# A change to a kernel

A Trainium2 kernel in raw Bass. Each change is traced through the code before it is run; then its result is given, and at the end why.

## The inputs

From the reference program:

~~~python
kernel_name = 'mk_adj_resnorm_d2_adj_r2_2d7a57'
~~~

The reference program's inputs, by name, type and shape:

~~~text
x: float32 [128, 64, 512]
adj: float32 [64, 64]
L0_gnn_bias: float32 [512]
L1_gnn_W_lang: float32 [512, 512]
L1_gnn_W_grav: float32 [512, 512]
L1_gnn_W_V: float32 [512, 512]
L1_gnn_W_O: float32 [512, 512]
L1_gnn_gate_logit: float32 []
L1_gnn_log_sigma: float32 []
~~~

## The kernel

This version passes the check below. Parts that the changes do not touch are left out, as marked.

~~~python
from contextlib import ExitStack
import concourse.bass as bass
# ... lines 3 to 9 stand in the diff
P = 128
EPS_LN = 1e-5
EPS_DEG = 1e-8
# ... lines 13 to 18 stand in the diff
        self.half, self.parity = half, parity
    def next(self):
        return Group(self.half + self.parity, 1 - self.parity)
    def prev(self):
        return Group(self.half - 1 + self.parity, 1 - self.parity)
    def count(self, per_group, n):
        return self.half * (2 * per_group) + (per_group * self.parity + n)
def resnorm_graph_kernel(nc, x, adj, bias, w_lang, w_grav, w_v, w_o, gate, log_sigma, out):
    B, N, D = x.shape
    DC = D // P
    GB = 8
    PAIRS = GB * N // P
# ... lines 31 to 41 stand in the diff
        def sb(name, shape, dt=F32):
            return ctx.enter_context(nc.sbuf_tensor(name, shape, dt))
        def bank(name):
            return ctx.enter_context(nc.psum_tensor(name, [P, 512], F32))
# ... lines 46 to 53 stand in the diff
        h_lo = sb("h_lo", [P, PAIRS, D], F16)
        ht_hi = [sb(f"ht_hi{i}", [P, DC, ROWS], F16) for i in range(2)]
        ht_lo = [sb(f"ht_lo{i}", [P, DC, ROWS], F16) for i in range(2)]
# ... lines 57 to 72 left out
        stats1 = sb("stats1", [P, PAIRS, 6])
        mv1 = sb("mv1", [P, PAIRS, 2])
        ve1 = sb("ve1", [P, PAIRS])
        rstd1 = sb("rstd1", [P, PAIRS])
# ... lines 77 to 96 left out
        square = [t[:, :, :, :, :].bitcast(F32).rearrange("p c b s n -> p (c b s n)") for t in (p_hi, p_lo)]
# ... lines 98 to 102 left out
        ones = sb("ones", [P, P])
        w_spread = sb("w_spread", [P, P])
        eye2 = sb("eye2", [P, N])
        eye_g = sb("eye_g", [P, N])
# ... lines 107 to 115 stand in the diff
        gate_b = sb("gate_b", [P, 1])
# ... lines 117 to 124 left out
        minus_half = sb("minus_half", [P, GB])
        eps_ln = sb("eps_ln", [P, PAIRS])
        ssq = sb("ssq", [P, 2 + DC])
        ssq_all = sb("ssq_all", [P, 3])
        rnorm = sb("rnorm", [P, 3])
# ... lines 130 to 137 left out
        front = [bank(f"front{i}") for i in range(2)]
        proj = [bank(f"proj{i}") for i in range(3)]
        ps_t = bank("ps_t")
        ps_v = bank("ps_v")
        ps_k = bank("ps_k")
# ... lines 143 to 150 left out
        x_loaded = [sem(f"x{i}_loaded") for i in range(2)]
        pool_const = sem("pool_const")
        dve_const = sem("dve_const")
# ... lines 154 to 163 left out
        norm_copied = sem("norm_copied")
        norm_pow = sem("norm_pow")
        scale_ready = sem("scale_ready")
        factors_ready = sem("factors_ready")
        mask_turned = sem("mask_turned")
# ... lines 169 to 174 stand in the diff
        y_ready = sem("y_ready")
        stats1_ready = sem("stats1_ready")
        mv1_ready = sem("mv1_ready")
        ve1_ready = sem("ve1_ready")
        rstd1_ready = sem("rstd1_ready")
        h_ready = sem("h_ready")
# ... lines 181 to 207 left out
        kt_done = sem("kt_done")
        kthi_ready = sem("kthi_ready")
# ... lines 210 to 225 left out
        def over_batches(square_, lo=0, hi=P):
            return square_[lo:hi, :].unsqueeze(1).to_broadcast([hi - lo, GB, N])
        L, GR = slice(0, N), slice(N, P)
        block = ctx.enter_context(nc.Block())
# ... lines 230 to 242 stand in the diff
            def transposes(g):
# ... lines 244 to 283 left out
            for p in range(PAIRS):
                if p < 3:
                    sp.wait_ge(out_ready, g_last_out + p + 1)
                else:
                    sp.wait_ge(out_ready_dve, 1)
# ... lines 289 to 324 stand in the diff
                    if first:
# ... lines 326 to 333 left out
                passes = [(k, a, b) for k in range(c, DC)
                          for a, b in ((l_hi, ht_hi), (l_hi, ht_lo), (l_lo, ht_hi))]
# ... lines 336 to 341 stand in the diff
            def values(g, p, first=False):
# ... lines 343 to 347 left out
                passes = [(k, a, b) for k in range(DC)
# ... lines 349 to 357 left out
            def gram(g, first):
# ... lines 359 to 364 left out
                for b in range(GB):
                    for n, (c, a, t) in enumerate(passes):
                        mm = pe.matmul(ps_t[:, b * N:(b + 1) * N],
                                       a[:, c, b, :, :].rearrange("p s n -> p (s n)"),
                                       t[g.parity][:, c, b * N:(b + 1) * N],
# ... lines 370 to 385 stand in the diff
                                   eye_g[:, :], start=False, stop=True, skip_group_check=True)
                mm.then_inc(sym_done, 1)
            def last_kernel_t(g):
                pe.wait_ge(ks_ready, g.count(1, 1))
                for b in (0, 2, 1, 3, 4, 6, 5, 7):
                    p, q = b // 4 * 2 + b % 2, b // 2 % 2
                    mm = pe.matmul(ps_v[q * N:(q + 1) * N, p * N:(p + 1) * N],
                                   ks_sb[:, b * N:(b + 1) * N], eye2[:, :], start=True, stop=True)
                mm.then_inc(kt_done, 1)
            def kernel_t(g):
                pe.wait_ge(kslo_ready, g.count(1, 1))
                for n, part in enumerate((ks_hi, ks_lo)):
                    for b in (0, 2, 1, 3, 4, 6, 5, 7):
                        p, q = b // 4 * 2 + b % 2, b // 2 % 2
                        mm = pe.matmul(ps_v[q * N:(q + 1) * N, p * N:(p + 1) * N],
                                       part[:, b * N:(b + 1) * N], eye2_16[:, :],
                                       start=(n == 0 and b in (0, 2)), stop=(n == 1), skip_group_check=True)
                mm.then_inc(kt_done, 1)
# ... lines 404 to 427 left out
            def back(g):
                last_kernel_t(g)
                pe.wait_ge(ktlo_ready, g.count(1, 1))
# ... lines 431 to 464 stand in the diff
                    values(g, 0, first)
                    values(g, 1)
                elif has_next:
# ... lines 468 to 470 left out
# ... lines 471 to 485 stand in the diff
                    last_residual(g, 2)
            def gram_of(s):
                for e in range(DC):
                    pe.wait_ge(w_rows_loaded[s][e], 16)
                    for k in range(DC):
                        mm = pe.matmul(weight_bank[k][:, 0:(k + 1) * P], w_raw[s][:, e, k * P:(k + 1) * P],
                                       w_raw[s][:, e, 0:(k + 1) * P], start=(e == 0), stop=(e == DC - 1))
                        if e == DC - 1:
                            mm.then_inc(gw_done, 1)
            pe.wait_ge(dve_const, 1)
# ... lines 496 to 505 stand in the diff
                    pe.wait_ge(wot_copied, c - 1)
                else:
                    pe.wait_ge(y_ready, c + 3)
                for e in range(DC):
                    mm = pe.transpose(front[c % 2][:, e * P:(e + 1) * P],
# ... lines 511 to 516 left out
            for k in range(DC):
                pe.wait_ge(g_copied, k + 1)
                for v in range(DC):
                    mm = pe.matmul(weight_bank[k][:, :], w_raw["v"][:, v, k * P:(k + 1) * P],
                                   wo_t[:, v, :], start=(v == 0), stop=(v == DC - 1))
                mm.then_inc(gw_done, 1)
# ... lines 523 to 535 stand in the diff
                act.activation(h_hi[:, p, :], h[g.parity][:, p, :], ACT.Copy).then_inc(hhi_ready, 1)
            def p_high(g, j, first):
                if j == 0 and not first:
                    act.wait_ge(gram_done, g.prev().count(1, 1))
                act.wait_ge(proj_done, g.count(12, j + 1))
                act.activation(p_hi[:, j % 4, :, j // 4, :], by_batch(proj[j % 3]),
                               ACT.Copy).then_inc(phi_ready, 1)
            def u_high(g, p):
                act.wait_ge(proj_done, g.count(12, 9 + p))
                act.activation(u_hi[:, p, :], proj[(8 + p) % 3][:, :], ACT.Copy).then_inc(uhi_ready, 1)
# ... lines 546 to 561 left out
            def kt_high(g):
                act.wait_ge(kt_done, g.count(1, 1))
                act.activation(kt_hi[:, :, :], ps_v[:, 0:PAIRS * N].rearrange("p (a n) -> p a n", a=PAIRS),
                               ACT.Copy).then_inc(kthi_ready, 1)
# ... lines 566 to 570 left out
            def normalise(g, p):
                act.wait_ge(nmr2_ready, g.count(1, 1))
                act.activation(o[:, p, :], o[:, p, :], ACT.Identity, scale=rstd2[:, p:p + 1],
                               bias=nmr2[:, p:p + 1]).then_inc(out_ready, 1)
            def m_high(half):
                act.wait_ge(scale_ready, 3)
                ks = slice(2 * half, 2 * half + 2)
                act.activation(m_hi[:, ks, :], m_f32[:, ks, :], ACT.Copy, scale=up[:, 2:3]).then_inc(wt_hi, 1)
            def back(g):
# ... lines 580 to 634 stand in the diff
                    normalise(before, 1)
                    normalise(before, 2)
# ... lines 637 to 644 stand in the diff
                    act.activation(l_f32["lang"][:, blk(k, 0) * P:blk(k, k) * P], weight_bank[k][:, 0:k * P], ACT.Copy)
                act.activation(l_f32["lang"][:, blk(k, k) * P:(blk(k, k) + 1) * P],
                               weight_bank[k][:, k * P:(k + 1) * P], ACT.Copy, scale=0.5).then_inc(l_copied, 1)
# ... lines 648 to 653 stand in the diff
            for p in range(PAIRS):
                h_high(Group(0, 0), p)
            act.wait_ge(small_loaded, 32)
# ... lines 657 to 663 stand in the diff
            for s_n, s in enumerate(("lang", "grav")):
# ... lines 665 to 670 stand in the diff
                act.activation(square[0][:, k * D:(k + 1) * D], m_f32[:, k, :], ACT.Square,
                               accum_out=ssq[:, 2 + k:3 + k]).then_inc(sq_summed, 1)
            act.wait_ge(sq_summed, 2 + DC)
# ... lines 674 to 685 stand in the diff
            def norm_rows(g, p, readers=None):
                dve.wait_ge(rstd1_ready, g.count(1, 1))
                if readers:
                    dve.wait_ge(sum_ready, readers.count(4, p + 1))
                dve.tensor_scalar(h[g.parity][:, p, :], y[:, p, :], mv1[:, p, 0:1], rstd1[:, p:p + 1],
                                  ALU.subtract, ALU.mult).then_inc(h_ready, 1)
# ... lines 692 to 695 left out
            def u_low(g, p):
                dve.wait_ge(uhi_ready, g.count(4, p + 1))
                dve.tensor_tensor(u_lo[:, p, :], proj[(8 + p) % 3][:, :], u_hi[:, p, :],
                                  ALU.subtract).then_inc(ulo_ready, 1)
            def kt_low(g):
                dve.wait_ge(kthi_ready, g.count(1, 1))
                dve.tensor_tensor(kt_lo[:, :, :], ps_v[:, 0:PAIRS * N].rearrange("p (a n) -> p a n", a=PAIRS),
                                  kt_hi[:, :, :], ALU.subtract).then_inc(ktlo_ready, 1)
            def p_low(g, j):
                dve.wait_ge(phi_ready, g.count(8, j + 1))
                dve.tensor_tensor(p_lo[:, j % 4, :, j // 4, :], by_batch(proj[j % 3]),
                                  p_hi[:, j % 4, :, j // 4, :], ALU.subtract).then_inc(plo_ready, 1)
# ... lines 708 to 713 left out
            def shifted(g):
                dve.tensor_tensor(by_batch(r_sb, N, P), by_batch(t_sb, N, P), over_columns(diag, N, P),
                                  ALU.subtract).then_inc(shifted_ready, 1)
# ... lines 717 to 737 left out
            def clamped_sums(g):
                dve.wait_ge(deg_ready, g.count(5, 2))
                dve.tensor_scalar(degm[:, :], degr[:, :], EPS_DEG, None, ALU.max).then_inc(deg_ready, 1)
# ... lines 741 to 759 left out
            def out_stats(g, p):
                dve.wait_ge(sum_ready, g.count(4, p + 1))
                dve.bn_stats(stats2[:, p, :], o[:, p, :]).then_inc(stats2_ready, 1)
            def out_moments(g):
                dve.wait_ge(stats2_ready, g.count(4, 4))
                dve.tensor_scalar(hold[:, :], stats2[:, 0, 0:1], 1.0, None, ALU.mult)
                for p in range(PAIRS):
                    dve.bn_aggr(mv2[:, p, :], stats2[:, p, :]).then_inc(mv2_ready, 1)
# ... lines 768 to 794 left out
            def back(g):
# ... lines 796 to 828 left out
                dve.bn_stats(stats2[:, 3, :], o[:, 3, :]).then_inc(stats2_ready, 1)
                moments(1)
                shift(1)
# ... lines 832 to 906 stand in the diff
                    h_low(nxt, 1)
                if has_prev:
                    out_stats(before, 2)
                if has_next:
                    u_low(g, 0)
                else:
                    dve.wait_ge(t_ready, g.count(1, 1))
                    dve.tensor_tensor(by_batch(t_diag), by_batch(t_sb), over_batches(eye2),
# ... lines 915 to 946 stand in the diff
            dve.tensor_copy(eye_l[:, :], ident[:, 0:N]).then_inc(dve_const, 1)
            dve.tensor_copy(eye_g[:, :], ident[:, N:P]).then_inc(dve_const, 1)
            dve.tensor_copy(eye2_16[:, :], eye2[:, :])
            dve.memset(rr[:, :], 1.0).then_inc(dve_const, 1)
            dve.tensor_copy(w_spread[GR, N:P], eye2[GR, :])
# ... lines 952 to 964 stand in the diff
                h_low(g0, p)
# ... lines 966 to 981 left out
            def weight_low(s_n):
                s = ("lang", "grav")[s_n]
                dve.wait_ge(wt_hi, s_n + 1)
                dve.scalar_tensor_tensor(out=l_lo[s][:, :, :].rearrange("p a b -> p (a b)"), in0=l_f32[s][:, :],
# ... lines 986 to 996 stand in the diff
            dve.tensor_tensor(cexp[:, :], sexp[:, :], down[:, 1:2], ALU.mult).then_inc(factors_ready, 1)
            dve.tensor_scalar(eps_nsq[:, :], up[:, 0:1], EPS_NORM_SQ, TINY, ALU.mult, ALU.max).then_inc(factors_ready, 1)
            dve.wait_ge(factors_ready, 3)
            m_copy(1)
# ... lines 1001 to 1015 stand in the diff
                                   ALU.subtract).then_inc(xlo_ready, 1)
            def h_low(g, p):
# ... lines 1018 to 1025 stand in the diff
                pool.wait_ge(last_ready, 2)
                for half in range(2):
                    pairs = slice(2 * half, 2 * half + 2)
                    pool.wait_ge(mv2_ready, g.count(4, 2 * half + 2))
# ... lines 1030 to 1033 left out
            def t_diagonal(g):
                pool.wait_ge(t_ready, g.count(1, 1))
                pool.tensor_tensor(by_batch(t_diag), by_batch(t_sb), over_batches(eye2),
                                   ALU.mult).then_inc(tdiag_ready, 1)
# ... lines 1038 to 1044 stand in the diff
                before = g.prev() if has_prev else None
# ... lines 1046 to 1055 stand in the diff
                    h_low(nxt, 3)
                inverse_norm(g)
                if has_prev:
                    ln2(before)
                if has_split:
                    x_low(split, 2)
                    x_low(split, 3)
# ... lines 1063 to 1067 left out
            pool.tensor_copy(eye2[L, :], ident[L, 0:N]).then_inc(pool_const, 1)
            pool.wait_ge(pool_const, 3)
            pool.tensor_copy(eye2[GR, :], ident[GR, N:P]).then_inc(pool_const, 1)
# ... lines 1071 to 1084 stand in the diff
def kernel(**inputs):
# ... lines 1086 to 1099 left out
~~~

## The check

Each version is built for the chip and then run in the instruction-level simulator with its race detector on. The run must end, and the outputs must be finite and agree with the reference within bounds. A version can fail by a data race, a semaphore race, a deadlock, NaN or inf, wrong values, a read of memory that it has not written, or a refusal by the build. The simulator fills memory that was never written with NaN and refuses most reads of bytes that still belong to an earlier tile.

## Change 1, to the kernel above

~~~diff
--- before.py
+++ after.py
@@ -3,7 +3,7 @@
 from concourse import mybir
 F32 = mybir.dt.float32
 F16 = mybir.dt.float16
-F32R = mybir.dt.float32r
+BF16 = mybir.dt.bfloat16
 ALU = mybir.AluOpType
 ACT = mybir.ActivationFunctionType
 X_AXIS = mybir.AxisListType.X
@@ -13,6 +13,9 @@
 EPS_NORM_SQ = 1e-16
 TINY = 1e-30
 FP16_NORM = 2048.0
+X_NORM = 32768.0
+W_NORM = 32768.0
+X_TINY = 1e-20
 WARM_START = 5
 class Group:
     def __init__(self, half, parity):
@@ -31,11 +34,13 @@
     ROWS = GB * N
     G = B // GB
     NBLK = DC * (DC + 1) // 2
+    XN = PAIRS * N + N
+    MIXED = (0, 2, 1, 3)
     g_last_out = PAIRS * (G - 1)
     assert N == 64 and D == 512 and G % 2 == 0 and ROWS == 512
     def blk(k, c):
         return k * (k + 1) // 2 + c
-    x_dram = x.rearrange("(g p q) n d -> g (q n) p d", g=G, p=PAIRS, q=2)
+    x_dram = x.rearrange("(g q p) n d -> g q n p d", g=G, p=PAIRS, q=2)
     out_dram = out.rearrange("(g p q) n d -> g (q n) p d", g=G, p=PAIRS, q=2)
     ctx = ExitStack()
     with ctx:
@@ -46,8 +51,9 @@
         def sem(name):
             return ctx.enter_context(nc.semaphore(name))
         x_in = [sb(f"x_in{i}", [P, PAIRS, D]) for i in range(2)]
-        x_hi = sb("x_hi", [P, PAIRS, D], F32R)
-        x_lo = sb("x_lo", [P, PAIRS, D], F32R)
+        x_hi = sb("x_hi", [P, PAIRS, D], F16)
+        x_lo = sb("x_lo", [P, PAIRS, D], F16)
+        x_square = sb("x_square", [P, PAIRS, D], BF16)
         y = sb("y", [P, PAIRS, D])
         h = [sb(f"h{i}", [P, PAIRS, D]) for i in range(2)]
         h_hi = sb("h_hi", [P, PAIRS, D], F16)
@@ -107,9 +113,20 @@
         eye_l = sb("eye_l", [P, N])
         adj2 = sb("adj2", [P, N])
         adj_sq = sb("adj_sq", [P, N])
-        wmix = sb("wmix", [P, P])
-        wmix_hi = sb("wmix_hi", [P, P], F32R)
-        wmix_lo = sb("wmix_lo", [P, P], F32R)
+        wmix = sb("wmix", [P, N])
+        wmix_hi = sb("wmix_hi", [P, N], F16)
+        wmix_lo = sb("wmix_lo", [P, N], F16)
+        wmix_square = sb("wmix_square", [P, N])
+        wssq = sb("wssq", [P, 1])
+        wbase = sb("wbase", [P, 1])
+        wscale = sb("wscale", [P, 1])
+        ones16 = sb("ones16", [P, P], BF16)
+        xssq = sb("xssq", [P, PAIRS])
+        xsum = sb("xsum", [P, 1], BF16)
+        xbase = sb("xbase", [P, 1])
+        xscale = sb("xscale", [P, 1])
+        xback = sb("xback", [P, 1])
+        xinv = [sb(f"xinv{i}", [P, 1]) for i in range(2)]
         not_eye = sb("not_eye", [P, N])
         mask = sb("mask", [P, N])
         bias_b = sb("bias_b", [P, D])
@@ -169,6 +186,18 @@
         wt_hi = sem("wt_hi")
         wt_lo = sem("wt_lo")
         l0_done = sem("l0_done")
+        xssq_ready = sem("xssq_ready")
+        xsum_ready = sem("xsum_ready")
+        xnorm_done = sem("xnorm_done")
+        xbase_ready = sem("xbase_ready")
+        xscale_ready = sem("xscale_ready")
+        xback_ready = sem("xback_ready")
+        xinv_ready = sem("xinv_ready")
+        xscaled_ready = sem("xscaled_ready")
+        wssq_ready = sem("wssq_ready")
+        wnorm_done = sem("wnorm_done")
+        wbase_ready = sem("wbase_ready")
+        wscale_ready = sem("wscale_ready")
         xhi_ready = sem("xhi_ready")
         xlo_ready = sem("xlo_ready")
         wmix_ready = sem("wmix_ready")
@@ -230,13 +259,15 @@
         @block.sync
         def _(sp):
             def load(g):
-                sp.dma_start(x_in[g.parity][:, :, :], x_dram[g.half * 2 + g.parity]).then_inc(x_loaded[g.parity], 16)
+                for q in range(2):
+                    sp.dma_start(x_in[g.parity][q * N:(q + 1) * N, :, :],
+                                 x_dram[g.half * 2 + g.parity][q]).then_inc(x_loaded[g.parity], 16)
             def store(g):
                 sp.wait_ge(out_ready, g.count(4, 4))
                 sp.dma_start(out_dram[g.half * 2 + g.parity], o[:, :, :]).then_inc(o_moved, 16)
             def reload(g):
                 if g is groups[0]:
-                    sp.wait_ge(l0_done, 4)
+                    sp.wait_ge(l0_done, 2)
                 else:
                     sp.wait_ge(xlo_ready, g.prev().count(4, 4))
                 load(Group(g.half + 1, g.parity))
@@ -289,36 +320,37 @@
                 sp.dma_start(out_dram[2 * end.half + end.parity][:, p, :], o[:, p, :]).then_inc(o_moved, 16)
             sp.wait_ge(o_moved, 16 + 16 * (G - 1 + PAIRS))
         def run(engine, iteration, back):
-            iteration(Group(0, 0), has_prev=False, has_next=True, has_split=True)
+            iteration(Group(0, 0), has_prev=False, has_next=True, has_split=True, has_square=True)
             with engine.Fori(0, G // 2 - 2) as i:
-                iteration(Group(i, 1), has_prev=True, has_next=True, has_split=True)
-                iteration(Group(i + 1, 0), has_prev=True, has_next=True, has_split=True)
-            iteration(Group(G // 2 - 2, 1), has_prev=True, has_next=True, has_split=True)
-            iteration(Group(G // 2 - 1, 0), has_prev=True, has_next=True, has_split=False)
-            iteration(Group(G // 2 - 1, 1), has_prev=True, has_next=False, has_split=False)
+                iteration(Group(i, 1), has_prev=True, has_next=True, has_split=True, has_square=True)
+                iteration(Group(i + 1, 0), has_prev=True, has_next=True, has_split=True, has_square=True)
+            iteration(Group(G // 2 - 2, 1), has_prev=True, has_next=True, has_split=True, has_square=False)
+            iteration(Group(G // 2 - 1, 0), has_prev=True, has_next=True, has_split=False, has_square=False)
+            iteration(Group(G // 2 - 1, 1), has_prev=True, has_next=False, has_split=False, has_square=False)
             back(Group(G // 2 - 1, 1))
         @block.tensor
         def _(pe):
             def keep_warm(products):
                 for _ in range(products):
                     pe.matmul(ps_k[:, 0:P], ones[:, :], ones[:, :], start=True, stop=True)
-            def mix(g, p, first=False):
-                if p >= 2:
-                    pe.wait_ge(y_ready, g.count(4, p - 1))
-                if first:
-                    if p == 0:
-                        pe.wait_ge(x_loaded[0], 16)
-                    passes = ((wmix, x_in[0]),)
+            def mix_waits(g, a):
+                pe.wait_ge(xlo_ready, g.prev().count(4, 2 * a + 2))
+                if a == 0:
+                    pe.wait_ge(h_ready, g.prev().count(4, 4))
                 else:
-                    pe.wait_ge(xlo_ready, g.prev().count(4, p + 1))
-                    if p < 2:
-                        pe.wait_ge(h_ready, g.prev().count(4, 3 + p))
-                    passes = ((wmix_hi, x_hi), (wmix_lo, x_hi), (wmix_hi, x_lo))
+                    pe.wait_ge(y_ready, g.count(4, 2))
+            def mix(g, a, first=False):
+                passes = ((wmix, x_in[0]),) if first else ((wmix_hi, x_hi), (wmix_lo, x_hi), (wmix_hi, x_lo))
                 for n, (w, x_part) in enumerate(passes):
-                    mm = pe.matmul(front[p % 2][:, :], w[:, :], x_part[:, p, :],
-                                   start=(n == 0), stop=(n == len(passes) - 1))
+                    for q in range(2):
+                        half = slice(q * N, (q + 1) * N)
+                        for side in range(2):
+                            mm = pe.matmul(front[q][side * N:(side + 1) * N, :], w[half, :], x_part[half, 2 * a + side, :],
+                                           start=(n == 0), stop=(n == len(passes) - 1))
                 mm.then_inc(l0_done, 1)
-            def project(g, j, first, attended=None):
+            def x_norm(g):
+                pe.matmul(ps_v[:, XN:XN + 1], ones16[:, :], xsum[:, :], start=True, stop=True).then_inc(xnorm_done, 1)
+            def project(g, j, first, attended=None, mixed=None):
                 c, s = j % 4, ("lang", "grav")[j // 4]
                 if j == 0:
                     pe.wait_ge(ht_loaded[g.parity], g.half * 128 + 128)
@@ -336,6 +368,8 @@
                 for n, (k, a, b) in enumerate(passes):
                     if attended and n == len(passes) - 1:
                         attend_waits(*attended)
+                    if mixed and n == len(passes) - 1:
+                        mix_waits(mixed, 1)
                     mm = pe.matmul(proj[j % 3][:, :], a[s][:, blk(k, c), :], b[g.parity][:, k, :],
                                    start=(n == 0), stop=(n == len(passes) - 1))
                 mm.then_inc(proj_done, 1)
@@ -370,16 +404,20 @@
                                        start=(b == 0 and n == 0), stop=(n == len(passes) - 1),
                                        skip_group_check=True)
                 mm.then_inc(gram_done, 1)
-            def spread(g, first):
+            def spread(g, first, split):
+                if split:
+                    pe.wait_ge(xbase_ready, split.prev().count(1, 1))
                 pe.wait_ge(shifted_ready, g.count(1, 1))
                 pe.wait_ge(r_ready, g.count(1, 1))
                 if not first:
                     pe.wait_ge(ktlo_ready, g.prev().count(1, 1))
                 pe.matmul(ps_v[:, :], w_spread[:, :], r_sb[:, :],
                           start=True, stop=True, skip_group_check=True).then_inc(spread_done, 1)
-            def symmetrise(g):
+            def symmetrise(g, mixed=None):
                 pe.wait_ge(t_ready, g.count(1, 1))
                 for b in range(GB):
+                    if mixed and b == GB - 1:
+                        mix_waits(mixed, 0)
                     pe.matmul(ps_t[L, b * N:(b + 1) * N], t_sb[:, b * N:(b + 1) * N],
                               eye_l[:, :], start=False, stop=True, skip_group_check=True)
                     mm = pe.matmul(ps_v[GR, b * N:(b + 1) * N], r_sb[:, b * N:(b + 1) * N],
@@ -431,34 +469,38 @@
                 pe.wait_ge(ulo_ready, g.count(4, 4))
                 for a in range(2):
                     attend(g, a, last_ku_bank, on_residual=(0, 1, 2))
-            def iteration(g, has_prev, has_next, has_split):
+            def iteration(g, has_prev, has_next, has_split, has_square):
                 first = not has_prev
                 before = g.prev() if has_prev else None
                 nxt = g.next() if has_next else None
-                if has_next:
+                split = nxt.next() if has_split else None
+                if has_next:
+                    if first:
+                        mix_waits(nxt, 0)
                     mix(nxt, 0)
-                    mix(nxt, 1)
                 if first:
                     pe.wait_ge(sq_summed, 2 + DC)
                     pe.wait_ge(norm_copied, 1)
                     pe.matmul(ps_k[:, 2:2 + DC], ones[:, :], ssq[:, 2:2 + DC], start=True, stop=True).then_inc(norm_done, 1)
                 project(g, 0, first)
-                if has_next:
-                    mix(nxt, 2)
                 project(g, 1, first)
                 project(g, 2, first)
-                if has_next:
-                    mix(nxt, 3)
-                project(g, 3, first)
+                project(g, 3, first, mixed=nxt)
+                if has_next:
+                    mix(nxt, 1)
+                project(g, 4, first)
                 if has_prev:
                     kernel_t(before)
-                project(g, 4, first, (before, 0, nxt) if has_prev else None)
+                if has_split:
+                    if first:
+                        pe.wait_ge(xsum_ready, 2)
+                    x_norm(split)
+                project(g, 5, first, (before, 0, nxt) if has_prev else None)
                 if has_prev:
                     attend(before, 0, ku_bank)
-                project(g, 5, first, (before, 1, nxt) if has_prev else None)
+                project(g, 6, first, (before, 1, nxt) if has_prev else None)
                 if has_prev:
                     attend(before, 1, ku_bank)
-                project(g, 6, first)
                 project(g, 7, first)
                 if first:
                     gram(g, first)
@@ -471,15 +513,15 @@
                 if has_next:
                     values(g, 2)
                     values(g, 3)
-                    spread(g, first)
-                    symmetrise(g)
+                    spread(g, first, split)
+                    symmetrise(g, split)
                 else:
                     last_residual(g, 0)
                     last_residual(g, 1)
                     gram(g, first)
                     values(g, 0)
                     values(g, 1)
-                    spread(g, first)
+                    spread(g, first, None)
                     symmetrise(g)
                     values(g, 2)
                     values(g, 3)
@@ -496,10 +538,13 @@
             keep_warm(WARM_START)
             gram_of("lang")
             pe.wait_ge(dve_const, 7)
-            pe.wait_ge(wmix_ready, 2)
             pe.matmul(ps_v[L, 0:N], mask[:, :], eye_l[:, :], start=True, stop=True).then_inc(mask_turned, 1)
-            for p in range(PAIRS):
-                mix(Group(0, 0), p, first=True)
+            pe.wait_ge(x_loaded[0], 32)
+            mix(Group(0, 0), 0, first=True)
+            pe.wait_ge(wssq_ready, 1)
+            pe.matmul(ps_k[:, 8:9], ones[:, :], wssq[:, :], start=True, stop=True).then_inc(wnorm_done, 1)
+            pe.wait_ge(y_ready, 2)
+            mix(Group(0, 0), 1, first=True)
             pe.wait_ge(o_moved, 16)
             for c in range(DC):
                 if c >= 2:
@@ -523,13 +568,24 @@
                 if k == 0:
                     pe.wait_ge(sq_summed, 2)
                     pe.matmul(ps_k[:, 0:2], ones[:, :], ssq[:, 0:2], start=True, stop=True).then_inc(norm_done, 1)
+                    pe.wait_ge(xsum_ready, 1)
+                    x_norm(Group(0, 1))
             run(pe, iteration, back)
         @block.scalar
         def _(act):
-            def x_high(g, p, first=False):
-                act.wait_ge(x_loaded[g.parity], g.half * 16 + 16)
-                if not first:
-                    act.wait_ge(l0_done, g.prev().count(4, p + 1))
+            def x_squares(g, p, first=False):
+                act.wait_ge(x_loaded[g.parity], g.half * 32 + 32)
+                if p == 0 and not first:
+                    act.wait_ge(xsum_ready, g.prev().count(1, 0))
+                act.activation(x_square[:, p, :], x_in[g.parity][:, p, :], ACT.Square,
+                               accum_out=xssq[:, p:p + 1]).then_inc(xssq_ready, 1)
+            def x_scaled(g, p):
+                act.wait_ge(xscale_ready, g.prev().count(1, 1))
+                act.activation(x_in[g.parity][:, p, :], x_in[g.parity][:, p, :], ACT.Copy,
+                               scale=xscale[:, 0:1]).then_inc(xscaled_ready, 1)
+            def x_high(g, p):
+                act.wait_ge(l0_done, g.prev().count(2, p // 2 + 1))
+                act.wait_ge(xscaled_ready, g.prev().count(4, p + 1))
                 act.activation(x_hi[:, p, :], x_in[g.parity][:, p, :], ACT.Copy).then_inc(xhi_ready, 1)
             def h_high(g, p):
                 act.wait_ge(h_ready, g.count(4, p + 1))
@@ -580,55 +636,74 @@
                 kt_high(g)
                 for p in range(3):
                     last_normalise(g, p)
-            def iteration(g, has_prev, has_next, has_split):
+            def iteration(g, has_prev, has_next, has_split, has_square):
                 first = not has_prev
                 before = g.prev() if has_prev else None
                 nxt = g.next() if has_next else None
                 split = nxt.next() if has_split else None
+                square = split.next() if has_square else None
                 if first:
                     m_high(0)
                 p_high(g, 0, first)
                 if first:
+                    x_squares(split, 0)
                     m_high(1)
                 p_high(g, 1, first)
+                if first:
+                    x_squares(split, 1)
+                p_high(g, 2, first)
+                if first:
+                    x_squares(split, 2)
+                    x_squares(split, 3)
                 if has_prev:
                     ks_high(before)
-                p_high(g, 2, first)
+                p_high(g, 3, first)
+                if has_prev:
+                    kt_high(before)
+                p_high(g, 4, first)
+                p_high(g, 5, first)
+                if has_split:
+                    x_scaled(split, 0)
+                    x_scaled(split, 1)
+                p_high(g, 6, first)
+                p_high(g, 7, first)
                 if has_split:
                     x_high(split, 0)
-                if has_prev:
-                    kt_high(before)
-                p_high(g, 3, first)
-                p_high(g, 4, first)
-                if has_split:
                     x_high(split, 1)
-                p_high(g, 5, first)
-                p_high(g, 6, first)
-                p_high(g, 7, first)
                 if has_next:
                     h_high(nxt, 0)
                     h_high(nxt, 1)
+                    u_high(g, 0)
                     h_high(nxt, 2)
-                if has_split:
-                    x_high(split, 2)
                 t_copy(g, first)
                 if has_next:
                     h_high(nxt, 3)
-                u_high(g, 0)
-                u_high(g, 1)
-                if has_next:
+                    if has_split:
+                        x_scaled(split, 2)
+                    u_high(g, 1)
+                    if has_square:
+                        x_squares(square, 0)
+                        x_squares(square, 1)
                     u_high(g, 2)
-                    if has_prev:
-                        normalise(before, 0)
+                    if has_split:
+                        x_scaled(split, 3)
+                    if has_square:
+                        x_squares(square, 2)
+                    u_high(g, 3)
+                    if has_split:
+                        x_high(split, 2)
+                    if has_square:
+                        x_squares(square, 3)
                     rectify(g)
                     exponent(g, first)
                     if has_prev:
-                        normalise(before, 1)
-                    u_high(g, 3)
-                    if has_prev:
-                        normalise(before, 2)
-                        normalise(before, 3)
+                        for p in range(PAIRS):
+                            normalise(before, p)
+                    if has_split:
+                        x_high(split, 3)
                 else:
+                    u_high(g, 0)
+                    u_high(g, 1)
                     normalise(before, 0)
                     rectify(g)
                     exponent(g)
@@ -637,8 +712,6 @@
                     u_high(g, 2)
                     normalise(before, 3)
                     u_high(g, 3)
-                if has_split:
-                    x_high(split, 3)
             for k in range(DC):
                 act.wait_ge(gw_done, k + 1)
                 if k:
@@ -648,6 +721,8 @@
             act.wait_ge(l_copied, DC)
             act.activation(square[0][:, 0:NBLK * P], l_f32["lang"][:, :], ACT.Square,
                            accum_out=ssq[:, 0:1]).then_inc(sq_summed, 1)
+            act.wait_ge(wmix_ready, 1)
+            act.activation(wmix_square[:, :], wmix[:, :], ACT.Square, accum_out=wssq[:, 0:1]).then_inc(wssq_ready, 1)
             for c in range(DC):
                 act.wait_ge(wot_done, c + 1)
                 act.activation(wo_t[:, c, :], front[c % 2][:, :], ACT.Copy).then_inc(wot_copied, 1)
@@ -657,7 +732,7 @@
             act.activation(gexp[:, :], gate_b[:, :], ACT.Exp, scale=-1.0).then_inc(act_const, 1)
             act.activation(sexp[:, :], lsig_b[:, :], ACT.Exp, scale=-2.0).then_inc(act_const, 1)
             for p in range(PAIRS):
-                x_high(Group(0, 1), p, first=True)
+                x_squares(Group(0, 1), p, first=True)
             act.wait_ge(g_copied, DC)
             act.activation(square[1][:, 0:NBLK * P], l_f32["grav"][:, :], ACT.Square,
                            accum_out=ssq[:, 1:2]).then_inc(sq_summed, 1)
@@ -665,6 +740,9 @@
                 act.wait_ge(scale_ready, 1)
                 act.activation(l_hi[s][:, :, :].rearrange("p a b -> p (a b)"), l_f32[s][:, :], ACT.Copy,
                                scale=up[:, s_n:s_n + 1]).then_inc(wt_hi, 1)
+            for p in range(PAIRS):
+                x_scaled(Group(0, 1), p)
+                x_high(Group(0, 1), p)
             act.wait_ge(sq_summed, 2)
             for k in range(DC):
                 act.wait_ge(m_copied, k + 1)
@@ -674,12 +752,28 @@
             run(act, iteration, back)
         @block.vector
         def _(dve):
+            def first_bias(g, p):
+                dve.wait_ge(l0_done, g.count(2, p // 2 + 1))
+                dve.tensor_tensor(y[:, MIXED[p], :], front[p % 2][:, :], bias_b[:, :], ALU.add).then_inc(y_ready, 1)
             def add_bias(g, p):
-                dve.wait_ge(l0_done, g.count(4, p + 1))
-                dve.tensor_tensor(y[:, p, :], front[p % 2][:, :], bias_b[:, :], ALU.add).then_inc(y_ready, 1)
+                dve.wait_ge(xinv_ready, g.prev().count(1, 1))
+                dve.wait_ge(l0_done, g.count(2, p // 2 + 1))
+                dve.scalar_tensor_tensor(out=y[:, MIXED[p], :], in0=front[p % 2][:, :], scalar=xinv[g.parity][:, 0:1],
+                                         in1=bias_b[:, :], op0=ALU.mult, op1=ALU.add).then_inc(y_ready, 1)
+            def x_sum(g):
+                dve.wait_ge(xssq_ready, g.prev().count(4, 4))
+                with nc.allow_low_precision(reason="sets a scale only, which is divided out again"):
+                    dve.reduce_sum(xsum[:, :], xssq[:, :], X_AXIS).then_inc(xsum_ready, 1)
+            def x_base(g):
+                dve.wait_ge(xnorm_done, g.prev().count(1, 1))
+                dve.tensor_scalar(xbase[:, :], ps_v[:, XN:XN + 1], X_TINY, X_NORM ** -2,
+                                  ALU.max, ALU.mult).then_inc(xbase_ready, 1)
+            def x_inverse(g):
+                dve.wait_ge(xback_ready, g.prev().count(1, 1))
+                dve.reciprocal(xinv[g.parity][:, :], xback[:, :]).then_inc(xinv_ready, 1)
             def row_stats(g, p):
                 dve.wait_ge(y_ready, g.count(4, p + 1))
-                dve.bn_stats(stats1[:, p, :], y[:, p, :]).then_inc(stats1_ready, 1)
+                dve.bn_stats(stats1[:, MIXED[p], :], y[:, MIXED[p], :]).then_inc(stats1_ready, 1)
             def row_moments(g):
                 for p in range(PAIRS):
                     dve.bn_aggr(mv1[:, p, :], stats1[:, p, :]).then_inc(mv1_ready, 1)
@@ -832,75 +926,82 @@
                 dve.wait_ge(nmr2_ready, g.count(1, 2))
                 dve.tensor_scalar(o[:, 3, :], o[:, 3, :], rstd2[:, 3:4], nmr2[:, 3:4],
                                   ALU.mult, ALU.add).then_inc(out_ready_dve, 1)
-            def iteration(g, has_prev, has_next, has_split):
+            def iteration(g, has_prev, has_next, has_split, has_square):
                 first = not has_prev
                 before = g.prev() if has_prev else None
                 nxt = g.next() if has_next else None
+                split = nxt.next() if has_split else None
+                if has_next:
+                    add_bias(nxt, 0)
+                if has_split and not first:
+                    x_sum(split)
                 if has_prev:
                     gravities(before)
-                if has_next:
-                    add_bias(nxt, 0)
-                if has_prev:
+                    u_low(before, 3)
                     row_sums(before)
-                    u_low(before, 3)
+                if has_next:
+                    row_stats(nxt, 0)
+                if has_prev:
                     scaled_sums(before)
-                    clamped_sums(before)
                 if has_next:
                     add_bias(nxt, 1)
                 if first:
                     m_scale()
                 if has_prev:
+                    clamped_sums(before)
+                p_low(g, 0)
+                if has_prev:
                     inverse_sums(before)
-                p_low(g, 0)
+                if has_next:
+                    row_stats(nxt, 1)
                 if has_prev:
                     row_factors(before)
-                if has_next:
-                    row_stats(nxt, 0)
+                p_low(g, 1)
                 if has_prev:
                     scale_rows(before)
-                if has_next:
-                    row_stats(nxt, 1)
-                p_low(g, 1)
+                p_low(g, 2)
+                if first:
+                    x_sum(split)
+                if has_next:
+                    add_bias(nxt, 2)
                 if has_prev:
                     rows_low(before)
-                p_low(g, 2)
-                if has_next:
-                    add_bias(nxt, 2)
-                if has_prev:
-                    kt_low(before)
                 if has_next:
                     add_bias(nxt, 3)
                     row_stats(nxt, 2)
+                    row_stats(nxt, 3)
+                if has_prev:
+                    kt_low(before)
+                if has_split:
+                    x_base(split)
+                if has_next:
+                    dve.wait_ge(stats1_ready, nxt.count(4, 4))
                 p_low(g, 3)
                 if has_next:
-                    row_stats(nxt, 3)
+                    row_moments(nxt)
+                p_low(g, 4)
                 if has_prev:
                     residual(before, 0, False)
-                if has_next:
-                    dve.wait_ge(stats1_ready, nxt.count(4, 4))
-                p_low(g, 4)
-                if has_next:
-                    row_moments(nxt)
-                if has_prev:
                     residual(before, 1, False)
+                p_low(g, 5)
+                if has_prev:
                     residual(before, 2, False)
-                p_low(g, 5)
-                if has_next and has_prev:
-                    norm_rows(nxt, 0, before)
-                if has_prev:
                     residual(before, 3, False)
                 p_low(g, 6)
                 p_low(g, 7)
+                if has_next:
+                    norm_rows(nxt, 0, before)
                 if first:
-                    norm_rows(nxt, 0)
                     for k in range(DC):
                         m_low(k)
                 if has_next:
                     norm_rows(nxt, 1, before)
+                if has_prev:
+                    out_stats(before, 0)
+                if has_next:
                     norm_rows(nxt, 2, before)
                     h_low(nxt, 0)
                 if has_prev:
-                    out_stats(before, 0)
                     out_stats(before, 1)
                 if has_next:
                     norm_rows(nxt, 3, before)
@@ -915,32 +1016,31 @@
                                       ALU.mult).then_inc(tdiag_ready, 1)
                 diagonals(g)
                 squared_norms(g)
+                shifted(g)
                 if has_prev:
                     out_stats(before, 3)
-                shifted(g)
-                if has_prev:
+                if not has_next:
                     out_moments(before)
-                if not has_next:
                     u_low(g, 0)
                 diagonal_matrices(g)
+                if has_prev and has_next:
+                    out_moments(before)
                 u_low(g, 1)
+                if has_split:
+                    x_inverse(split)
+                if has_next:
+                    u_low(g, 2)
                 if has_prev:
                     out_shift(before)
-                if has_next:
-                    u_low(g, 2)
                 similarities(g)
             dve.memset(ones[:, :], 1.0).then_inc(dve_const, 1)
             dve.memset(minus_half[:, :], -0.5).then_inc(half_ready, 1)
             dve.wait_ge(adj_loaded, 32)
             dve.tensor_tensor(adj_sq[:, :], adj2[:, :], adj2[:, :], ALU.mult).then_inc(dve_const, 1)
             dve.wait_ge(dve_const, 2)
-            dve.wait_ge(pool_const, 7)
-            dve.tensor_tensor(wmix[L, L], adj_sq[L, :], eye2[L, :], ALU.add)
-            dve.tensor_tensor(wmix[GR, GR], adj_sq[GR, :], eye2[GR, :], ALU.add).then_inc(dve_const, 1)
-            dve.wait_ge(dve_const, 3)
-            dve.tensor_copy(wmix_hi[:, :], wmix[:, :]).then_inc(wmix_ready, 1)
-            dve.wait_ge(wmix_ready, 1)
-            dve.tensor_tensor(wmix_lo[:, :], wmix[:, :], wmix_hi[:, :], ALU.subtract).then_inc(wmix_ready, 1)
+            dve.wait_ge(pool_const, 6)
+            dve.tensor_tensor(wmix[:, :], adj_sq[:, :], eye2[:, :], ALU.add).then_inc(wmix_ready, 1)
+            dve.tensor_copy(ones16[:, :], ones[:, :]).then_inc(dve_const, 1)
             dve.tensor_scalar(not_eye[:, :], eye2[:, :], -1.0, 1.0, ALU.mult, ALU.add).then_inc(dve_const, 1)
             dve.wait_ge(dve_const, 4)
             dve.tensor_tensor(mask[:, :], adj2[:, :], not_eye[:, :], ALU.mult).then_inc(dve_const, 1)
@@ -952,13 +1052,15 @@
             g0 = Group(0, 0)
             dve.wait_ge(bias_loaded, 16)
             for p in range(PAIRS):
-                add_bias(g0, p)
+                first_bias(g0, p)
             for p in range(PAIRS):
                 row_stats(g0, p)
             dve.wait_ge(stats1_ready, 4)
             row_moments(g0)
             dve.wait_ge(mask_turned, 1)
             dve.tensor_copy(w_spread[L, 0:N], ps_v[L, 0:N]).then_inc(factors_ready, 1)
+            dve.wait_ge(wnorm_done, 1)
+            dve.tensor_scalar(wbase[:, :], ps_k[:, 8:9], X_TINY, W_NORM ** -2, ALU.max, ALU.mult).then_inc(wbase_ready, 1)
             for p in range(PAIRS):
                 norm_rows(g0, p)
             for p in range(PAIRS):
@@ -986,11 +1088,18 @@
                                          scalar=up[:, s_n:s_n + 1],
                                          in1=l_hi[s][:, :, :].rearrange("p a b -> p (a b)"),
                                          op0=ALU.mult, op1=ALU.subtract).then_inc(wt_lo, 1)
+            dve.wait_ge(wscale_ready, 1)
+            dve.tensor_scalar(wmix_hi[:, :], wmix[:, :], wscale[:, 0:1], None, ALU.mult).then_inc(wmix_ready, 1)
+            dve.wait_ge(wmix_ready, 2)
+            dve.scalar_tensor_tensor(out=wmix_lo[:, :], in0=wmix[:, :], scalar=wscale[:, 0:1], in1=wmix_hi[:, :],
+                                     op0=ALU.mult, op1=ALU.subtract).then_inc(wmix_ready, 1)
+            x_sum(Group(0, 1))
             m_copy(0)
             dve.wait_ge(norm_done, 1)
             dve.tensor_scalar(ssq_all[:, 0:2], ps_k[:, 0:2], TINY, None, ALU.max).then_inc(norm_copied, 1)
             dve.wait_ge(norm_pow, 1)
             dve.tensor_scalar(up[:, 0:2], rnorm[:, 0:2], FP16_NORM, None, ALU.mult).then_inc(scale_ready, 1)
+            x_base(Group(0, 1))
             dve.wait_ge(scale_ready, 1)
             dve.reciprocal(down[:, 0:2], up[:, 0:2]).then_inc(scale_ready, 1)
             dve.wait_ge(scale_ready, 2)
@@ -1001,15 +1110,24 @@
             weight_low(0)
             weight_low(1)
             m_copy(2)
+            x_inverse(Group(0, 1))
             m_copy(3)
             run(dve, iteration, back)
         @block.gpsimd
         def _(pool):
-            def inverse_std(g, mv_ready, mv, ve_ready, ve, rstd_ready, rstd):
+            def inverse_std(g, mv_ready, mv, ve_ready, ve, rstd_ready, rstd, between=None):
                 pool.wait_ge(mv_ready, g.count(4, 4))
                 pool.tensor_tensor(ve[:, :], mv[:, :, 1], eps_ln[:, :], ALU.add).then_inc(ve_ready, 1)
+                if between:
+                    x_scale(between)
                 pool.wait_ge(ve_ready, g.count(1, 1))
                 pool.tensor_tensor(rstd[:, :], ve[:, :], minus_half[:, 0:PAIRS], ALU.pow).then_inc(rstd_ready, 1)
+            def x_scale(g):
+                pool.wait_ge(xbase_ready, g.prev().count(1, 1))
+                pool.tensor_tensor(xscale[:, :], xbase[:, :], minus_half[:, 0:1], ALU.pow).then_inc(xscale_ready, 1)
+            def x_back(g):
+                pool.wait_ge(xscale_ready, g.prev().count(1, 1))
+                pool.tensor_tensor(xback[:, :], xscale[:, :], wscale[:, :], ALU.mult).then_inc(xback_ready, 1)
             def x_low(g, p):
                 pool.wait_ge(xhi_ready, g.prev().count(4, p + 1))
                 pool.tensor_tensor(x_lo[:, p, :], x_in[g.parity][:, p, :], x_hi[:, p, :],
@@ -1018,8 +1136,8 @@
                 pool.wait_ge(hhi_ready, g.count(4, p + 1))
                 pool.tensor_tensor(h_lo[:, p, :], h[g.parity][:, p, :], h_hi[:, p, :],
                                    ALU.subtract).then_inc(hlo_ready_pool, 1)
-            def ln1(g):
-                inverse_std(g, mv1_ready, mv1, ve1_ready, ve1, rstd1_ready, rstd1)
+            def ln1(g, between=None):
+                inverse_std(g, mv1_ready, mv1, ve1_ready, ve1, rstd1_ready, rstd1, between)
             def ln2(g):
                 inverse_std(g, mv2_ready, mv2, ve2_ready, ve2, rstd2_ready, rstd2)
             def last_ln2(g):
@@ -1038,7 +1156,7 @@
             def inverse_norm(g):
                 pool.wait_ge(nsq_ready, g.count(1, 1))
                 pool.tensor_tensor(rr[L, :], nsq[L, :], minus_half[L, :], ALU.pow).then_inc(rr_ready, 1)
-            def iteration(g, has_prev, has_next, has_split):
+            def iteration(g, has_prev, has_next, has_split, has_square):
                 if not has_prev:
                     pool.wait_ge(norm_copied, 3)
                     pool.tensor_tensor(rnorm[:, 2:3], ssq_all[:, 2:3], minus_half[:, 2:3], ALU.pow).then_inc(norm_pow, 1)
@@ -1046,10 +1164,11 @@
                 nxt = g.next() if has_next else None
                 split = g.next().next() if has_split else None
                 if has_next:
-                    ln1(nxt)
+                    ln1(nxt, split)
                 if has_split:
                     x_low(split, 0)
                     x_low(split, 1)
+                    x_back(split)
                 if has_next:
                     h_low(nxt, 2)
                     t_diagonal(g)
@@ -1071,14 +1190,18 @@
             pool.wait_ge(pool_const, 4)
             pool.memset(w_spread[:, :], 0.0).then_inc(pool_const, 1)
             pool.memset(eps_ln[:, :], EPS_LN).then_inc(pool_const, 1)
-            pool.memset(wmix[:, :], 0.0).then_inc(pool_const, 1)
-            pool.wait_ge(pool_const, 7)
+            pool.wait_ge(pool_const, 6)
             pool.wait_ge(half_ready, 1)
             ln1(Group(0, 0))
+            pool.wait_ge(wbase_ready, 1)
+            pool.tensor_tensor(wscale[:, :], wbase[:, :], minus_half[:, 0:1], ALU.pow).then_inc(wscale_ready, 1)
+            pool.wait_ge(norm_copied, 1)
+            pool.tensor_tensor(rnorm[:, 0:2], ssq_all[:, 0:2], minus_half[:, 0:2], ALU.pow).then_inc(norm_pow, 1)
+            pool.wait_ge(wscale_ready, 1)
+            x_scale(Group(0, 1))
+            x_back(Group(0, 1))
             for p in range(PAIRS):
                 x_low(Group(0, 1), p)
-            pool.wait_ge(norm_copied, 1)
-            pool.tensor_tensor(rnorm[:, 0:2], ssq_all[:, 0:2], minus_half[:, 0:2], ALU.pow).then_inc(norm_pow, 1)
             run(pool, iteration, last_ln2)
 _INS = ["x", "adj", "L0_gnn_bias", "L1_gnn_W_lang", "L1_gnn_W_grav", "L1_gnn_W_V", "L1_gnn_W_O",
         "L1_gnn_gate_logit", "L1_gnn_log_sigma"]
~~~

### Trace

1. Hunks in order.
- Names: `F32R` goes, `BF16`, `X_NORM`, `W_NORM`, `X_TINY`, `XN`, `MIXED` come. `x_dram` becomes `(g q p)`.
- Buffers: `x_hi`/`x_lo` and `wmix_hi`/`wmix_lo` become fp16, `wmix` `[P, N]`. New are `x_square`, `xssq`, `xsum`, `xbase`, `xscale`, `xback`, `xinv`, `ones16` and the `w*` scales, with twelve semaphores.
- SP: two loads per group, `reload` waits `l0_done` 2.
- PE: `mix` in 64-row halves into `front[q]`, `x_norm` into `ps_v[:, XN:XN+1]`, moved waits, wmix norm in `ps_k[:, 8:9]`.
- ACT: `x_squares`, `x_scaled`, new order. DVE: scaled `add_bias`, `x_sum`, `x_base`, `x_inverse`. Pool: `x_scale`, `x_back`, no wmix memset.

2. Layout. x_in rows q*64.. at slot p hold batch 4q+p. `mix(g, a)` writes `front[q][side*N...]` from slot 2a+side, so bank q holds batches 4q+2a and 4q+2a+1, which is pair 2q+a. For bias step p, q=p%2 and a=p//2, giving pairs 0, 2, 1, 3, which is `MIXED`. The output order `(g p q)` puts pair*2+side back. Row tiles 0 and 64 write different banks, which the Trainium skill's PSUM page requires. Closed.

3. Counts. `l0_done` now rises 2 per group. `add_bias` waits `count(2, p // 2 + 1)`, and `x_high` waits for the mix that last read those slots. SP's first reload waits 2, after both fp32 mixes of group 0. `x_loaded` rises 32 per group and is waited at `half * 32 + 32`, a full total. `dve_const` loses the wmix increment and gains ones16, so 4 and 7 keep their meaning. `pool_const` loses its seventh, and the shown waits drop to 6.

4. Front reuse. `mix(nxt, 1)` is preceded by `y_ready` count 2, waited in `project(g, 3, ..., mixed=nxt)`. `mix(split, 0)` is preceded by the `h_ready` wait in `symmetrise`, and all four `norm_rows` follow the bias adds and residuals on DVE. Both are fine.

5. Is `xsum` written before `x_norm` reads it in a middle trip? PE has no xsum wait there. However `y_ready` 2 for nxt comes from `add_bias(nxt, 1)`, which DVE issues after `x_sum(split)`; DVE is strict FIFO. In the first trip x_sum comes later, and `pe.wait_ge(xsum_ready, 2)` covers it. The next x_sum follows `x_base`, which waited `xnorm_done`. Closed.

6. Scale chain. `xscale` is rewritten by Pool only after `x_low(.., 3)` of the earlier group, which waited on xhi and therefore on all four scalings. `xback` is rewritten after `mv1_ready`, which DVE raises after the prior `x_inverse`. `xinv` alternates by parity. `xssq` is guarded by `xsum_ready`: group 2 waits 1, group 3 waits 2. A unit group norm scaled to 32768 keeps elements under fp16's maximum, and the product scale is divided out. The values hold.

7. Prologue progress. DVE `wbase` needs `wnorm_done`, which needs ACT's `wssq`, which needs `wmix_ready` 1 and the lang copies. Pool makes wscale before waiting `norm_copied`; DVE waits wscale before writing `norm_copied`. PE's `x_norm` needs `xsum_ready` 1, from DVE after wscale. Then come `x_base`, Pool `x_scale`, ACT `x_scaled`/`x_high` and Pool `x_back`, and DVE `x_inverse`. No cycle.

8. Loop progress. ACT `x_scaled(split, 0)` needs Pool after `mv1_ready` and `xbase_ready`. DVE reaches `x_base` after `kt_low`, which needs ACT's `kt_high`, placed before p_high 4. PE's `kernel_t` and `x_norm` follow project 4, for which `p_low(1)` suffices. ACT's early `x_squares(square)` needs SP to have reloaded group g+3 before ACT reaches `normalise(before)`. The SP loop order is left out, so no verdict rests on it.

9. Operands. `square` in ACT's iteration is a local name; the buffer list of that name is used outside it. All four `iteration` definitions take `has_square`. PSUM inputs stay at one per DVE instruction, and Pool touches SBUF only. The reduction to bf16 sits under `allow_low_precision`. Legal as printed.

10. ps_v. XN = 256+64 = 320, same 2 KiB bank as the kernel transposes in columns 0..255. In a middle trip PE runs `kernel_t(before)`, whose last matmul does `then_inc(kt_done, 1)`, and then, with no wait for `has_split` and not first, `x_norm(split)`: a write to `ps_v[:, 320]` on all 128 partitions.
ACT's `kt_high` is released by that same `kt_done` and reads `ps_v[:, 0:PAIRS * N]` on all 128 partitions. DVE's `kt_low` then reads the bank as well.
Does anything order `x_norm` against these reads? `ktlo_ready` of before is waited in `attend_waits` and in `spread`, and x_norm sits ahead of both. The `y_ready` wait in project 3 comes earlier than `kernel_t`. Nothing does.

11. Disjoint columns do not save it. The PSUM page of the Trainium skill says a TensorE write and a ScalarE read in one bank and quadrant collide even at different columns. The kernel itself guards such a case: `pe.wait_ge(norm_copied, 1)` stands before PE writes `ps_k[:, 2:2 + DC]` while DVE reads `ps_k[:, 0:2]`. ACT is normally already waiting at `kt_high`, since p_high 3 only needs project 3 and project 4 runs twelve matmuls before `kernel_t`. The two accesses can therefore start close together.

12. Other bank pairs. `x_base` follows `kt_low` on DVE, which waited `kthi_ready`, so the ACT and DVE reads are apart. `spread` waits `xbase_ready`. The first trip has no `kernel_t`, and the prologue's `x_norm` follows the mask copy through `xsum_ready`. The wmix norm's read of ps_k precedes the `g_copied` increments on DVE, and PE waits `g_copied` 1 before its next write to ps_k. Only step 10 stays open.

13. Weighing. Layout, counts, scales and prologue close. The unordered `x_norm` write beside `kt_high`'s read of bank `ps_v` is first met in the second iteration. The forecast is a PSUM bank conflict, with doubt over whether the detector sees this pair, since the bytes are disjoint and the write is short.

Verdict before the run: it fails with a data race (chance of passing: 44 in 100).

### Result

The version failed with a data race.

~~~text
PsumBankConflict: PSUM bank conflict (core 0): Activation READ(ps_v) and the earlier PE WRITE(ps_v) both use PSUM bank 6, partitions 0-31, and nothing orders them: the earlier instruction is PE instruction #459 and engine Activation is only synchronized with PE instructions through #458.
Prior Instruction I-972 :  PE Matmult out=[dt.float32@ps_v_set+320:[[512, 128], [1, 1]]] in=[dt.bfloat16@xsum_set:[[1, 128], [1, 1]], dt.bfloat16@ones16_set:[[128, 128], [1, 128]]] start_tensor_calc=True stop_tensor_calc=True tile_size=(128, 128) tile_position=(0, 0)  update:S[xnorm_done]++1
Current Instruction I-2961 : ACT Activation wait:S[kt_done]>=R[Activation_tmp_2937] out=[dt.float16@kt_hi_set:[[256, 128], [1, 256]]] in=[dt.float32@ps_v_set:[[512, 128], [1, 256]], 0, 1, 0] func=ActivationFunctionType.Copy  update:S[kthi_ready]++1
~~~

## Trying a fix

Step 10 found this fault: the PE write to `ps_v_set+320` is `x_norm(split)`, instruction #459, one past the `kt_done` increment at #458 that releases `kt_high`. The repair puts that write behind the `kslo_ready` wait but ahead of the matmul that raises `kt_done`.

~~~diff
--- before.py
+++ after.py
@@ -431,6 +431,8 @@
                                    ks_sb[:, b * N:(b + 1) * N], eye2[:, :], start=True, stop=True)
                 mm.then_inc(kt_done, 1)
-            def kernel_t(g):
+            def kernel_t(g, split=None):
                 pe.wait_ge(kslo_ready, g.count(1, 1))
+                if split:
+                    x_norm(split)
                 for n, part in enumerate((ks_hi, ks_lo)):
                     for b in (0, 2, 1, 3, 4, 6, 5, 7):
@@ -491,8 +493,7 @@
                 project(g, 4, first)
                 if has_prev:
-                    kernel_t(before)
-                if has_split:
-                    if first:
-                        pe.wait_ge(xsum_ready, 2)
+                    kernel_t(before, split)
+                elif has_split:
+                    pe.wait_ge(xsum_ready, 2)
                     x_norm(split)
                 project(g, 5, first, (before, 0, nxt) if has_prev else None)
~~~

`kt_done` now covers the norm write, and `kslo_ready` already guards the whole bank. The starts in `kernel_t` clear bits, not the data in column 320, and `x_base` still follows `kt_low` and `xnorm_done`. No count changes and no wait is added. The remaining risk lies in what the stopped run had not reached, above all the early `x_squares(square)` against the left-out SP order. Chance of passing: 80 in 100.

The patched version passed the check.

The pass confirms that the write to column 320 is now ordered with both readers of `ps_v`, and that no second fault shows, though the patched version was not run on a chip. The patch cures the fault: `x_norm(split)` keeps its work and gains no new wait. Waiting for `ktlo_ready` before `x_norm` would also order the pair. That `kslo_ready` guards the whole bank rests partly on left-out lines.

## Why change 1 failed

Engines conflict by PSUM bank and 32-partition quadrant, not by column, as the Trainium skill's PSUM page states. Before the change, `spread` was, in the printed lines, the next PE write to `ps_v` after `kernel_t`, behind its `ktlo_ready` wait, so both readers had finished.

A chip would be exposed too: that page measured a TensorE write beside a ScalarE read as `PSUM_COLLISION` with wrong reads, disjoint columns included. This kernel was not run on a chip.

The trace in hindsight. The forecast was right. Steps 10 and 11 decided it and hold: the first found the unordered pair, the second supplied the bank-and-quadrant rule.

Step 13's doubt whether the detector sees disjoint bytes is settled: it does. Step 8 left the SP loop order open, its lines being left out. The patched version ran to the end, so that order does not deadlock with the early `x_squares(square)`.

To carry over. When a matmul is added into spare columns of a PSUM bank, check that every other engine's access to that bank and quadrant is ordered with it. It is enough that the reader waits, directly or through another engine's wait, on a semaphore raised by this matmul or a later one, or that the matmul comes after a wait that shows the reader has finished. A reader released by the matmul before it, with no such wait, is not ordered.
